# A change to a kernel

A Trainium2 kernel in Tile for eight cores. Each change is traced through the code before it is run; then its result is given, and at the end why.

## The inputs

From the reference program:

~~~python
kernel_name = 'mk_seq_postln_d1_jaxref_r4_b829c3'
~~~

The reference program's inputs, by name, type and shape, before any split over the cores:

~~~text
L0_attn_x: bfloat16 [8, 512, 256]
L0_attn_norm1_w: bfloat16 [256]
L0_attn_norm1_b: bfloat16 [256]
L0_attn_gate_w: bfloat16 [256, 512]
L0_attn_gate_b: bfloat16 [512]
L0_attn_state_w: bfloat16 [256, 256]
L0_attn_state_b: bfloat16 [256]
L0_attn_out_w: bfloat16 [256, 256]
L0_attn_out_b: bfloat16 [256]
L0_attn_norm2_w: bfloat16 [256]
L0_attn_norm2_b: bfloat16 [256]
L0_attn_mlp_w1: bfloat16 [256, 1024]
L0_attn_mlp_b1: bfloat16 [1024]
L0_attn_mlp_w2: bfloat16 [1024, 256]
L0_attn_mlp_b2: bfloat16 [256]
L0_ffn_ln_gamma: bfloat16 [256]
L0_ffn_ln_beta: bfloat16 [256]
L0_ffn_abel_w: bfloat16 [256, 256]
L0_ffn_abel_b: bfloat16 [256]
L0_ffn_moe_gate_w: bfloat16 [256, 8]
L0_ffn_moe_gate_b: bfloat16 [8]
L0_ffn_ew1: bfloat16 [8, 256, 512]
L0_ffn_eb1: bfloat16 [8, 512]
L0_ffn_ew2: bfloat16 [8, 512, 256]
L0_ffn_eb2: bfloat16 [8, 256]
L0_ffn_gens: bfloat16 [3, 256, 256]
L0_ffn_gc_w: bfloat16 [512, 1]
L0_ffn_gc_b: bfloat16 [1]
~~~

## The kernel

This version passes the check below.

~~~python
import math
from contextlib import ExitStack
import concourse.bass as bass
from concourse import mybir
from concourse.kernels.custom_comms.mesh import tile_mesh_allgather_device
from concourse.masks import make_identity
F32 = mybir.dt.float32
F32R = mybir.dt.float32r
BF = mybir.dt.bfloat16
I32 = mybir.dt.int32
ACT = mybir.ActivationFunctionType
OP = mybir.AluOpType
AX = mybir.AxisListType
EPS = 1e-5
NWARM = 15
CHUNKS = ((0,), (1, 2), (3,))
GROUPS = [list(range(8))]
def input_shard_spec():
    return {"L0_attn_x": (("core_a", "core_b", "hbm"), None, None)}
def run(*streams):
    live = [[g, n] for g, n in streams]
    while live:
        for s in list(live):
            for _ in range(s[1]):
                try:
                    next(s[0])
                except StopIteration:
                    live.remove(s)
                    break
def kernel(tc, ins, outs):
    nc = tc.nc
    I = {k.replace("L0_", ""): v for k, v in ins.items()}
    out = outs[0]
    V, S, G, T = nc.vector, nc.scalar, nc.gpsimd, nc.tensor
    with ExitStack() as st:
        const = st.enter_context(tc.sbuf_pool(name="const", bufs=1))
        work = st.enter_context(tc.sbuf_pool(name="work", bufs=2))
        psA = st.enter_context(tc.psum_pool(name="psA", bufs=3))
        psU = st.enter_context(tc.psum_pool(name="psU", bufs=3))
        psX = st.enter_context(tc.psum_pool(name="psX", bufs=1))
        psC = st.enter_context(tc.psum_pool(name="psC", bufs=1))
        def ct(name, shape, dt=F32):
            return const.tile(shape, dt, name=name, tag=name)
        def wt(name, shape, dt=F32, bufs=None, tag=None):
            return work.tile(shape, dt, name=name, tag=tag or name, bufs=bufs)
        def bank(pool, dt=F32, shape=(128, 2, 256)):
            tag = {id(psA): "A", id(psU): "U", id(psX): "X", id(psC): "C"}[id(pool)]
            return pool.tile(list(shape), dt, name="bank" + tag, tag=tag)
        xb = ct("xb", [128, 4, 256], BF)
        xsrc = I["attn_x"][0].rearrange("(t p) d -> p t d", p=128)
        nc.sync.dma_start(out=xb[:, 0:2, :], in_=xsrc[:, 0:2, :])
        nc.sync.dma_start(out=xb[:, 2:4, :], in_=xsrc[:, 2:4, :])
        sw_b = ct("sw_b", [128, 2, 256], BF)
        S.dma_start(out=sw_b[:], in_=I["attn_state_w"].rearrange("(k p) n -> p k n", p=128))
        cols = {}
        def vec_rows(name, keys, eng):
            t = ct(name, [64, 128], BF)
            r = 0
            for key, n in keys:
                src = I[key]
                src = src.rearrange("e (m p) -> (e m) p", p=128) if len(src.shape) == 2 else src.rearrange("(m p) -> m p", p=128)
                eng.dma_start(out=t[r:r + n, :], in_=src)
                cols[key] = (name, r)
                r += n
            return t, r
        vE, nE = vec_rows("vrowE", (("attn_norm1_w", 2), ("attn_norm1_b", 2), ("attn_gate_b", 4), ("attn_state_b", 2)), nc.sync)
        def wr(key, k, n):
            t = ct("w_" + key, [128, k, n], F32R)
            G.dma_start(out=t[:], in_=I[key].rearrange("(k p) n -> p k n", p=128))
            return t
        def wb(src, name, k, n, eng=nc.sync):
            t = ct("w_" + name, [128, k, n], BF)
            eng.dma_start(out=t[:], in_=src.rearrange("(k p) n -> p k n", p=128))
            return t
        gw_b = wb(I["attn_gate_w"], "gate_b16", 2, 512, S)
        idb = ct("idb", [128, 128], BF)
        make_identity(nc, idb[:])
        idf = ct("idf", [128, 128], F32)
        make_identity(nc, idf[:])
        state_w = ct("w_attn_state_w", [128, 2, 256], F32R)
        gate_w = ct("w_attn_gate_w", [128, 2, 512], F32R)
        out_w = ct("w_attn_out_w", [128, 2, 256], F32R)
        G.tensor_copy(gate_w[:, 0, :], gw_b[:, 0, :])
        G.tensor_copy(gate_w[:, 1, :], gw_b[:, 1, :])
        G.tensor_copy(state_w[:], sw_b[:])
        pid = nc.sync.partition_id()
        gi = nc.sync.snap(pid % 3)
        gh = nc.sync.snap((pid // 3) % 2)
        gen = ct("gen", [128, 2, 256], BF)
        for k in range(2):
            r0 = gh * 128 if k == 0 else 128 - gh * 128
            for q in range(2):
                c0 = gh * 128 if q == 0 else 128 - gh * 128
                nc.sync.dma_start(out=gen[:, k, q * 128:(q + 1) * 128],
                                  in_=I["ffn_gens"][bass.ds(gi, 1), bass.ds(r0, 128), bass.ds(c0, 128)].rearrange("o p n -> p (o n)"))
        ow_b = wb(I["attn_out_w"], "out_b16", 2, 256)
        G.tensor_copy(out_w[:], ow_b[:])
        brow = ct("brow", [2, 256], BF)
        nc.sync.dma_start(out=brow[0:1, :], in_=I["attn_out_b"].rearrange("(o n) -> o n", o=1))
        nc.sync.dma_start(out=brow[1:2, :], in_=I["attn_mlp_b2"].rearrange("(o n) -> o n", o=1))
        mlp_w1 = wb(I["attn_mlp_w1"], "mlp1", 2, 1024)
        vL, nL = vec_rows("vrowL", (("attn_norm2_w", 2), ("attn_norm2_b", 2), ("attn_mlp_b1", 8), ("ffn_ln_gamma", 2),
                                    ("ffn_ln_beta", 2), ("ffn_eb1", 32)), nc.sync)
        mlp_w2 = wb(I["attn_mlp_w2"], "mlp2", 8, 256)
        ew1 = ct("ew1", [128, 8, 2, 512], BF)
        ew2 = ct("ew2", [128, 8, 4, 256], BF)
        def ld_e1(e):
            nc.sync.dma_start(out=ew1[:, e:e + 2].rearrange("p e k n -> p (e k) n"), in_=I["ffn_ew1"][e:e + 2].rearrange("e (k p) n -> p (e k) n", p=128))
        def ld_e2(e):
            nc.sync.dma_start(out=ew2[:, e:e + 2].rearrange("p e k n -> p (e k) n"), in_=I["ffn_ew2"][e:e + 2].rearrange("e (k p) n -> p (e k) n", p=128))
        mg_b = wb(I["ffn_moe_gate_w"], "mg_b16", 2, 8)
        moe_gw = ct("moe_gw", [128, 2, 8], F32R)
        G.tensor_copy(moe_gw[:], mg_b[:])
        abel_w = wb(I["ffn_abel_w"], "abel", 2, 256)
        arow = ct("arow", [1, 264], BF)
        nc.sync.dma_start(out=arow[:, 256:264], in_=I["ffn_moe_gate_b"].rearrange("(o n) -> o n", o=1))
        nc.sync.dma_start(out=arow[:, 0:256], in_=I["ffn_abel_b"].rearrange("(o n) -> o n", o=1))
        ld_e1(0)
        eb2 = ct("eb2", [8, 256], BF)
        nc.sync.dma_start(out=eb2[:], in_=I["ffn_eb2"][:, :])
        gcw = ct("gcw", [128, 512], BF)
        nc.sync.dma_start(out=gcw[:], in_=I["ffn_gc_w"].rearrange("a b -> (a b)").rearrange("(o n) -> o n", o=1).to_broadcast([128, 512]))
        gcb = ct("gcb", [128, 1], BF)
        nc.sync.dma_start(out=gcb[:], in_=I["ffn_gc_b"].rearrange("(o n) -> o n", o=1).to_broadcast([128, 1]))
        ld_e2(0)
        for e in (2, 4, 6):
            ld_e1(e)
            ld_e2(e)
        ones = ct("ones", [2, 128], BF)
        V.memset(ones[:], 1.0)
        warm = ct("warm", [128, 1], F32)
        V.memset(warm[:], 0.0)
        epst = ct("epst", [128, 1], F32)
        V.memset(epst[:], EPS)
        def table(name, after):
            ld = S.preload_act_table_set(name)
            for a in after:
                tc.add_manual_dep(ld.ins, a.ins.name, mybir.DependencyInfo(mybir.DependencyClass.NoSync, mybir.DependencyReason.DATA), reason="table order")
            return ld
        def behind(inst, ld):
            tc.add_manual_dep(inst.ins, ld.ins.name, mybir.DependencyInfo(mybir.DependencyClass.NoSync, mybir.DependencyReason.DATA), reason="table order")
        ld0 = table("natural_log_exp_and_others", [])
        mhalf = ct("mhalf", [128, 4], F32)
        G.memset(mhalf[:], -0.5)
        om = ct("om", [128, 128], F32)
        V.memset(om[:], 1.0)
        wz = ct("wz", [128, 256], BF)
        V.memset(wz[:], 0.0)
        iota = ct("iota", [128, 8], F32)
        G.iota(iota[:], pattern=[[1, 8]], base=0, channel_multiplier=0, allow_small_or_imprecise_dtypes=True)
        vecs = {}
        def make_vec(name, rows, n):
            p = bank(psA, BF, (128, 64))
            T.transpose(p[:, :n], rows[:n, :], idb[:n, :n])
            v = ct("v" + name, [128, n], F32)
            V.tensor_copy(v[:], p[:, :n])
            vecs[name] = v
        def col(key, m, n=1):
            name, r = cols[key]
            return vecs[name][:, r + m:r + m + n]
        tab = [ld0]
        ldg = []
        def stats(mv, j, src, tag):
            bs = wt("bs" + tag, [128, 6], bufs=4)
            V.bn_stats(bs[:], src)
            V.bn_aggr(mv[:, j, :], bs[:])
        def rstd_of(mv, n, tag, act=False):
            rs = wt("rs" + tag, [128, n])
            if act:
                behind(S.activation(rs[:], mv[:, :, 1], ACT.Ln, bias=epst[:]), tab[-1])
                last = S.activation(rs[:], rs[:], ACT.Exp, scale=-0.5)
                if tag == "2":
                    ldg.append(table("gelu_and_others", [last]))
            else:
                V.tensor_scalar(rs[:], mv[:, :, 1], EPS, None, op0=OP.add)
                G.tensor_tensor(rs[:], rs[:], mhalf[:, 0:n], op=OP.pow)
            return rs
        def negmul(mv, rs, j, tag):
            t = wt("nm" + tag, [128, 1], bufs=4)
            V.scalar_tensor_tensor(t[:], mv[:, j, 0:1], -1.0, rs, op0=OP.mult, op1=OP.mult)
            return t
        ybuf = ct("ybuf", [128, 2, 512], F32R)
        def front():
            wp = bank(psC, shape=(128, 256))
            for _ in range(NWARM):
                T.matmul(wp[:], lhsT=wz[:, 0:128], rhs=wz[:], start=True, stop=True)
            xtp = bank(psA, BF, (128, 2, 512))
            for t in range(4):
                for f in range(2):
                    T.transpose(xtp[:, f, t * 128:(t + 1) * 128], xb[:, t, f * 128:(f + 1) * 128], idb[:])
            mv = wt("mv1", [128, 4, 2])
            for t in range(4):
                stats(mv, t, xb[:, t, :], "1")
            rs = rstd_of(mv, 4, "1", act=True)
            xT = wt("xT", [128, 2, 512], BF, bufs=1)
            for f in range(2):
                S.copy(xT[:, f, :], xtp[:, f, :])
            make_vec("vrowE", vE, nE)
            wneg = wt("wneg", [128, 2])
            jw = wt("jw", [128, 256], BF, bufs=1)
            for k in range(2):
                S.activation(jw[:], sw_b[:, k, :], ACT.Copy, scale=-1.0 / 256, accum_out=wneg[:, k:k + 1])
            vv = wt("vv", [128, 2, 2])
            V.tensor_tensor(vv[:, :, 0], col("attn_norm1_w", 0, 2), wneg[:], op=OP.mult)
            vhl = wt("vhl", [128, 2, 2], BF)
            V.tensor_copy(vhl[:, :, 0], vv[:, :, 0])
            V.tensor_tensor(vhl[:, :, 1], vv[:, :, 0], vhl[:, :, 0], op=OP.subtract)
            bw = wt("bw", [128, 2])
            V.tensor_tensor(bw[:], col("attn_norm1_b", 0, 2), wneg[:], op=OP.mult)
            V.scalar_tensor_tensor(vv[:, :, 1], col("attn_state_b", 0, 2), 1.0 / 256, bw[:], op0=OP.mult, op1=OP.subtract)
            scp = bank(psU, shape=(128, 2))
            for k in range(2):
                T.matmul(scp[:], lhsT=om[:], rhs=vv[:, k, :], start=k == 0, stop=k == 1)
            sc = wt("sc", [128, 2])
            V.tensor_copy(sc[:], scp[:])
            zrp = bank(psU, shape=(128, 4, 2))
            for t in range(4):
                for k in range(2):
                    T.matmul(zrp[:, t, :], lhsT=xT[:, k, t * 128:(t + 1) * 128], rhs=vhl[:, k, :], start=k == 0, stop=k == 1)
            zr = wt("zr", [128, 4])
            V.tensor_reduce(zr[:], zrp[:], axis=AX.X, op=OP.add)
            V.scalar_tensor_tensor(zr[:], mv[:, :, 0], sc[:, 0:1], zr[:], op0=OP.mult, op1=OP.subtract)
            V.tensor_tensor(zr[:], zr[:], rs[:], op=OP.mult)
            zc = wt("zc", [128, 4])
            V.tensor_scalar(zc[:], zr[:], sc[:, 1:2], 40.0, op0=OP.add, op1=OP.min)
            behind(S.activation(zc[:], zc[:], ACT.Exp), ld0)
            S.activation(zc[:], zc[:], ACT.Ln, bias=1.0)
            dd = wt("dd", [128, 2, 4])
            V.scalar_tensor_tensor(dd[:, 0, :], zr[:], sc[:, 1:2], zc[:], op0=OP.add, op1=OP.max)
            last = S.activation(dd[:, 1, :], dd[:, 0, :], ACT.Exp, scale=-1.0)
            lds = table("silu_and_others", [last])
            xn = wt("xn", [128, 4, 256], bufs=1)
            for t in range(4):
                if t != 1:
                    V.tensor_scalar(xn[:, t, :], xb[:, t, :], mv[:, t, 0:1], rs[:, t:t + 1], op0=OP.subtract, op1=OP.mult)
                else:
                    nm = negmul(mv, rs[:, t:t + 1], t, "1")
                    S.activation(xn[:, t, :], xb[:, t, :], ACT.Identity, bias=nm[:], scale=rs[:, t:t + 1])
            tps = [bank(psA, shape=(128, 512)) for _ in range(2)]
            xnT = wt("xnT", [128, 2, 512], F32R, bufs=1)
            for h in range(2):
                sl = slice(h * 256, h * 256 + 256)
                for f in range(2):
                    for t in (2 * h, 2 * h + 1):
                        T.transpose(tps[f][:, t * 128:(t + 1) * 128], xn[:, t, f * 128:(f + 1) * 128], idf[:])
                S.activation(xnT[:, 0, sl], tps[0][:, sl], ACT.Identity, bias=col("attn_norm1_b", 0), scale=col("attn_norm1_w", 0))
                V.tensor_scalar(xnT[:, 1, sl], tps[1][:, sl], col("attn_norm1_w", 1), col("attn_norm1_b", 1), op0=OP.mult, op1=OP.add)
            dlb, dAb = bank(psX, shape=(128, 512)), bank(psC, shape=(128, 512))
            for q, p in enumerate((dlb, dAb)):
                for t in range(4):
                    T.matmul(p[:, t * 128:(t + 1) * 128], lhsT=dd[:, q, t:t + 1].to_broadcast([128, 128]), rhs=idf[:], start=True, stop=True)
            yield
            dls = wt("dls", [128, 512], bufs=1)
            S.copy(dls[:], dlb[:])
            silus = []
            gt = wt("gt", [128, 2, 512], bufs=1)
            gg = wt("gg", [128, 2, 512], F32R, bufs=1)
            for m in range(4):
                gp = bank(psU, shape=(128, 512))
                for k in range(2):
                    T.matmul(gp[:], lhsT=gate_w[:, k, m * 128:(m + 1) * 128], rhs=xnT[:, k, :], start=k == 0, stop=k == 1)
                silus.append(S.activation((gt if m < 2 else gg)[:, m % 2, :], gp[:], ACT.Silu, bias=col("attn_gate_b", m)))
                behind(silus[-1], lds)
            xg = wt("xg", [128, 2, 512], F32R, bufs=1)
            for m in range(2):
                V.tensor_tensor(xg[:, m, :], xnT[:, m, :].bitcast(F32), gt[:, m, :], op=OP.mult)
            yield
            ups, bps = [], []
            for dst, src in ((ups, xg), (bps, gg)):
                for m in range(2):
                    p = bank(psU if len(ups) + len(bps) < 3 else psA, shape=(128, 512))
                    for k in range(2):
                        T.matmul(p[:], lhsT=state_w[:, k, m * 128:(m + 1) * 128], rhs=src[:, k, :], start=k == 0, stop=k == 1)
                    dst.append(p)
            tab.append(table("natural_log_exp_and_others", silus))
            yield
            v = wt("v", [128, 2, 512], bufs=1, tag="xn")
            ud = wt("ud", [128, 2, 512], bufs=1, tag="gt")
            for c, tl in enumerate(CHUNKS):
                a, b = tl[0] * 128, tl[-1] * 128 + 128
                sl = slice(a, b)
                for m in range(2):
                    V.scalar_tensor_tensor(ud[:, m, sl], ups[m][:, sl], col("attn_state_b", m), dls[:, sl], op0=OP.add, op1=OP.mult)
                for m in range(2):
                    V.scalar_tensor_tensor(v[:, m, sl], bps[m][:, sl], col("attn_state_b", m), ud[:, m, sl], op0=OP.add, op1=OP.mult)
                    init = 0.0 if c == 0 else ybuf[:, m, a - 1:a].bitcast(F32)
                    V.tensor_tensor_scan(ybuf[:, m, sl], dAb[:, sl], v[:, m, sl], init, op0=OP.mult, op1=OP.add)
                if c == 0:
                    make_vec("vrowL", vL, nL)
                yield
        st_ = [dict() for _ in CHUNKS]
        def x1_into(p, t, last):
            T.matmul(p, lhsT=idb[:], rhs=xb[:, t, :], start=True, stop=False)
            if not last:
                T.matmul(p, lhsT=idb[:], rhs=xb[:, t, :], start=False, stop=False)
            r = 1 if last else 2
            T.matmul(p, lhsT=ones[0:r, :], rhs=brow[0:r, :], start=False, stop=False)
            for k in range(2):
                T.matmul(p, lhsT=ybuf[:, k, t * 128:(t + 1) * 128], rhs=out_w[:, k, :], start=False, stop=last and k == 1)
        def normalize(dst, src, mv, rs, j, tag):
            if j % 2 == 0:
                V.tensor_scalar(dst, src, mv[:, j, 0:1], rs, op0=OP.subtract, op1=OP.mult)
            else:
                nm = negmul(mv, rs, j, tag)
                S.activation(dst, src, ACT.Identity, bias=nm[:], scale=rs)
        def pre(c):
            d, tl = st_[c], CHUNKS[c]
            n = len(tl)
            N = n * 128
            x1 = bank(psA, shape=(128, n, 256))
            mv = wt("mv2", [128, n, 2])
            for j in range(n):
                x1_into(x1[:, j, :], tl[j], True)
                stats(mv, j, x1[:, j, :], "2")
            rs = rstd_of(mv, n, "2", act=c == 0)
            yield
            x2 = wt("x2", [128, n, 256], BF, bufs=1)
            for j in range(n):
                normalize(x2[:, j, :], x1[:, j, :], mv, rs[:, j:j + 1], j, "2")
            tp = bank(psA, BF, (128, 2, N))
            for f in range(2):
                for j in range(n):
                    T.transpose(tp[:, f, j * 128:(j + 1) * 128], x2[:, j, f * 128:(f + 1) * 128], idb[:])
            yield
            x2T = wt("x2T", [128, 2, N], BF)
            S.activation(x2T[:, 0, :], tp[:, 0, :], ACT.Identity, bias=col("attn_norm2_b", 0), scale=col("attn_norm2_w", 0))
            V.tensor_scalar(x2T[:, 1, :], tp[:, 1, :], col("attn_norm2_w", 1), col("attn_norm2_b", 1), op0=OP.mult, op1=OP.add)
            yield
            hT = wt("hT", [128, 8, N], BF, bufs=1)
            q = 4 // n
            for h in range(8 // q):
                hp = bank(psA, shape=(128, q, N))
                for mm in range(q):
                    m = q * h + mm
                    for k in range(2):
                        T.matmul(hp[:, mm, :], lhsT=mlp_w1[:, k, m * 128:(m + 1) * 128], rhs=x2T[:, k, :], start=k == 0, stop=k == 1)
                for mm in range(q):
                    m = q * h + mm
                    behind(S.activation(hT[:, m, :], hp[:, mm, :], ACT.Gelu, bias=col("attn_mlp_b1", m)), ldg[0])
                yield
            s = bank(psA, shape=(128, n, 256))
            mv = wt("mv3", [128, n, 2])
            for j in range(n):
                x1_into(s[:, j, :], tl[j], False)
                for k in range(8):
                    T.matmul(s[:, j, :], lhsT=hT[:, k, j * 128:(j + 1) * 128], rhs=mlp_w2[:, k, :], start=False, stop=k == 7)
                stats(mv, j, s[:, j, :], "3")
                yield
            rs = wt("rs3", [128, 2, n])
            V.tensor_scalar(rs[:, 0, :], mv[:, :, 1], 1.0 + EPS, EPS * EPS, op0=OP.mult, op1=OP.add)
            V.tensor_scalar(rs[:, 1, :], mv[:, :, 1], EPS, None, op0=OP.add)
            for i in range(2):
                G.tensor_tensor(rs[:, i, :], rs[:, i, :], mhalf[:, 0:n], op=OP.pow)
            xf = wt("xf", [128, n, 256], bufs=1)
            for j in range(n):
                normalize(xf[:, j, :], s[:, j, :], mv, rs[:, 0, j:j + 1], j, "3")
            yield
            tp = bank(psA, shape=(128, 2, N))
            for f in range(2):
                for j in range(n):
                    T.transpose(tp[:, f, j * 128:(j + 1) * 128], xf[:, j, f * 128:(f + 1) * 128], idf[:])
            yield
            xfT = wt("xfT", [128, 2, N], F32R, bufs=1)
            xfb = wt("xfb", [128, 2, N], BF)
            for f in range(2):
                V.tensor_scalar(xfb[:, f, :], tp[:, f, :], col("ffn_ln_gamma", f), col("ffn_ln_beta", f), op0=OP.mult, op1=OP.add)
                S.activation(xfT[:, f, :], tp[:, f, :], ACT.Identity, bias=col("ffn_ln_beta", f), scale=col("ffn_ln_gamma", f))
            d.update(xfb=xfb)
            yield
            lp = bank(psA, shape=(128, n, 8))
            for j in range(n):
                T.matmul(lp[:, j, :], lhsT=ones[0:1, :], rhs=arow[:, 256:264], start=True, stop=False)
                for k in range(2):
                    T.matmul(lp[:, j, :], lhsT=xfT[:, k, j * 128:(j + 1) * 128], rhs=moe_gw[:, k, :], start=False, stop=k == 1)
            lg = wt("lg", [128, n, 8])
            V.tensor_copy(lg[:], lp[:])
            m8 = wt("m8", [128, n, 8])
            i8 = wt("i8", [128, n, 8], mybir.dt.uint32)
            for j in range(n):
                V.max(m8[:, j, :], lg[:, j, :])
                V.max_index(i8[:, j, :], m8[:, j, :], lg[:, j, :])
            w12 = wt("w12", [128, n, 2])
            V.tensor_tensor(w12[:, :, 0], m8[:, :, 0], m8[:, :, 1], op=OP.subtract)
            V.tensor_tensor(w12[:, :, 1], m8[:, :, 1], m8[:, :, 0], op=OP.subtract)
            S.activation(w12[:], w12[:], ACT.Tanh, scale=0.5)
            fi = wt("fi", [128, n, 2])
            V.tensor_copy(fi[:], i8[:, :, 0:2])
            V.tensor_scalar(w12[:], w12[:], 0.5, 0.5, op0=OP.mult, op1=OP.add)
            W = wt("W", [128, n, 8], BF)
            wa = wt("wa", [128, n, 2, 8])
            for j in range(n):
                for q2 in range(2):
                    V.tensor_scalar(wa[:, j, q2, :], iota[:], fi[:, j, q2:q2 + 1], w12[:, j, q2:q2 + 1], op0=OP.is_equal, op1=OP.mult)
            V.tensor_tensor(W[:], wa[:, :, 0, :], wa[:, :, 1, :], op=OP.add)
            yield
            wbc = wt("wbc", [128, 8, N], BF)
            wT = bank(psA, BF, (8, N))
            for j in range(n):
                T.transpose(wT[:, j * 128:(j + 1) * 128], W[:, j, :], idb[:])
            WT = wt("WT", [8, N], BF)
            V.tensor_copy(WT[:], wT[:])
            d.update(wbc=wbc, WT=WT)
            for e0 in range(0, 8, q):
                wp = bank(psA, shape=(128, q, N))
                for ee in range(q):
                    for j in range(n):
                        T.matmul(wp[:, ee, j * 128:(j + 1) * 128], lhsT=W[:, j, e0 + ee:e0 + ee + 1].to_broadcast([128, 128]),
                                 rhs=idb[:], start=True, stop=True)
                if e0 // q % 2 == 0:
                    V.tensor_copy(wbc[:, e0:e0 + q, :], wp[:])
                else:
                    S.copy(wbc[:, e0:e0 + q, :], wp[:])
                yield
            rs2 = wt("rs2", [128, n])
            irs = wt("irs", [128, n])
            V.reciprocal(irs[:], rs[:, 0, :])
            V.scalar_tensor_tensor(rs2[:], rs[:, 1, :], 2.0, irs[:], op0=OP.mult, op1=OP.mult)
            ap_ = bank(psA, shape=(128, n, 256))
            for j in range(n):
                T.matmul(ap_[:, j, :], lhsT=ones[0:1, :], rhs=arow[:, 0:256], start=True, stop=False)
                for k in range(2):
                    T.matmul(ap_[:, j, :], lhsT=xfb[:, k, j * 128:(j + 1) * 128], rhs=abel_w[:, k, :], start=False, stop=k == 1)
            ab = wt("ab", [128, n, 256])
            S.activation(ab[:], ap_[:], ACT.Gelu)
            yield
            abg = wt("abg", [128, n])
            junk = wt("junk", [128, 256], bufs=1)
            for j in range(n):
                V.scalar_tensor_tensor(junk[:], ab[:, j, :], 0.5, gcw[:, 0:256], op0=OP.mult, op1=OP.mult, accum_out=abg[:, j:j + 1])
            gb2 = wt("gb2", [128, n])
            V.scalar_tensor_tensor(gb2[:], gcb[:].to_broadcast([128, n]), 0.5, abg[:], op0=OP.mult, op1=OP.add)
            base = wt("base", [128, n, 256])
            for j in range(n):
                V.scalar_tensor_tensor(base[:, j, :], xf[:, j, :], rs2[:, j:j + 1], ab[:, j, :], op0=OP.mult, op1=OP.add)
            d.update(ab=ab, gb2=gb2, base=base)
            yield
        def experts(c):
            d, n = st_[c], len(CHUNKS[c])
            N = n * 128
            q = 4 // n
            def l1(e):
                h = wt("h", [128, 4, N], BF, bufs=3)
                for g in range(4 // q):
                    up = bank(psU, shape=(128, q, N))
                    for mm in range(q):
                        m = q * g + mm
                        for k in range(2):
                            T.matmul(up[:, mm, :], lhsT=ew1[:, e, k, m * 128:(m + 1) * 128], rhs=d["xfb"][:, k, :], start=k == 0, stop=k == 1)
                    for mm in range(q):
                        m = q * g + mm
                        S.activation(h[:, m, :], up[:, mm, :], ACT.Gelu, bias=col("ffn_eb1", 4 * e + m))
                return h
            def scale(e, h):
                hs = wt("hs", [128, 4, N], BF, bufs=3)
                V.tensor_tensor(hs[:], h[:], d["wbc"][:, e, :].unsqueeze(1).to_broadcast([128, 4, N]), op=OP.mult)
                return hs
            h = l1(0)
            yield
            for e in range(8):
                hs = scale(e, h)
                if e < 7:
                    h = l1(e + 1)
                    yield
                if e == 0:
                    acc = bank(psC, shape=(128, 2, N))
                    d["acc"] = acc
                    for m in range(2):
                        T.matmul(acc[:, m, :], lhsT=eb2[:, m * 128:(m + 1) * 128], rhs=d["WT"][:], start=m == 0, stop=False, skip_group_check=True)
                for m in range(2):
                    for k in range(4):
                        T.matmul(acc[:, m, :], lhsT=ew2[:, e, k, m * 128:(m + 1) * 128], rhs=hs[:, k, :], start=False,
                                 stop=e == 7 and k == 3, skip_group_check=True)
                yield
        def esb(name, dt=F32R, bufs=1):
            return work.tile([128, 2, 256], dt, name=name, tag=name, bufs=bufs)
        flip = [0]
        def ebank():
            flip[0] ^= 1
            return bank(psX if flip[0] or flip[0:] == [2] else psC)
        def eprod(lT, rr, pool=None):
            p = bank(pool) if pool is not None else ebank()
            for m in range(2):
                for k in range(2):
                    T.matmul(p[:, m, :], lhsT=lT[:, k, m * 128:(m + 1) * 128], rhs=rr[:, k, :], start=k == 0, stop=k == 1)
            return p
        def etrans(src, dst, pool=None):
            p = bank(pool) if pool is not None else ebank()
            s32 = src[:].bitcast(F32)
            for a in range(2):
                for b in range(2):
                    T.transpose(p[:, a, b * 128:(b + 1) * 128], s32[:, b, a * 128:(a + 1) * 128], idf[:])
            S.copy(dst[:], p[:])
        every = ct("every", [128, 8, 256], F32)
        def expm_mine():
            NS = 4
            q = 2.0 ** -NS
            cf = [1.0 / math.factorial(k) for k in range(8)]
            A = esb("eA")
            G.tensor_copy(A[:], gen[:])
            AT = esb("eAT")
            p = bank(psX, BF, (128, 2, 256))
            for a in range(2):
                for b in range(2):
                    T.transpose(p[:, a, b * 128:(b + 1) * 128], gen[:, b, a * 128:(a + 1) * 128], idb[:])
            S.copy(AT[:], p[:])
            kI = ct("kI", [128, 8, 128], F32R)
            for k, c in enumerate(cf):
                G.tensor_scalar(kI[:, k, :], idf[:], c * q if k % 4 == 1 else c, None, op0=OP.mult)
            B2, B2T, B3, B4T = (esb(n) for n in ("eB2", "eB2T", "eB3", "eB4T"))
            S.mul(B2[:], eprod(AT, A)[:], q * q)
            S.mul(B2T[:], eprod(A, AT)[:], q * q)
            S.mul(B3[:], eprod(AT, B2)[:], q)
            V.tensor_copy(B4T[:], eprod(B2, B2T)[:])
            yield
            def poly(pm, m, k0, first):
                for i, src in ((1, A), (2, B2), (3, B3)):
                    T.matmul(pm, lhsT=kI[:, k0 + i, :], rhs=src[:, m, :], start=first and i == 1, stop=False, skip_group_check=True)
                T.matmul(pm[:, m * 128:(m + 1) * 128], lhsT=kI[:, k0, :], rhs=kI[:, 0, :], start=False, stop=True, skip_group_check=True)
            Tm = esb("eT")
            p = ebank()
            for m in range(2):
                poly(p[:, m, :], m, 4, True)
            V.tensor_copy(Tm[:], p[:])
            yield
            E = esb("eE", bufs=2)
            p = ebank()
            for m in range(2):
                for k in range(2):
                    T.matmul(p[:, m, :], lhsT=B4T[:, k, m * 128:(m + 1) * 128], rhs=Tm[:, k, :], start=k == 0, stop=False, skip_group_check=True)
                poly(p[:, m, :], m, 0, False)
            V.tensor_copy(E[:], p[:])
            ET = esb("eET", bufs=2)
            etrans(E, ET)
            yield
            for i in range(NS - 1):
                p, pT = eprod(ET, E), eprod(E, ET)
                E, ET = esb("eE", bufs=2), esb("eET", bufs=2)
                V.tensor_copy(E[:], p[:])
                S.copy(ET[:], pT[:])
                yield
            p = ebank()
            fin = esb("eFin", F32)
            for k in range(2):
                T.matmul(p[:, 0, :], lhsT=ET[:, k, 0:128], rhs=E[:, k, :], start=k == 0, stop=k == 1)
            V.tensor_copy(fin[:, 0, :], p[:, 0, :])
            tile_mesh_allgather_device(tc, every[:], fin[:, 0, :], "R p f -> S p R f", replica_groups=GROUPS)
        R = ct("R", [128, 2, 258], F32R)
        def rot():
            Er = []
            for i in range(3):
                t = esb(("eB2", "eB2T", "eB3")[i])
                G.tensor_copy(t[:, 0, :], every[:, i, :])
                for q in range(2):
                    G.tensor_copy(t[:, 1, q * 128:(q + 1) * 128], every[:, i + 3, (1 - q) * 128:(2 - q) * 128])
                Er.append(t)
            yield
            E1T, E0T, M = esb("eA"), esb("eB4T"), esb("eT")
            etrans(Er[1], E1T, psX)
            yield
            etrans(Er[0], E0T, psX)
            yield
            V.tensor_copy(M[:], eprod(E1T, Er[2], psX)[:])
            yield
            p = eprod(E0T, M, psX)
            S.copy(R[:, :, 0:256], p[:])
            rg = wt("rg", [128, 2, 2])
            V.memset(rg[:], 0.0)
            jk = wt("junk", [128, 256], bufs=1)
            for k in range(2):
                V.scalar_tensor_tensor(jk[:], R[:, k, 0:256].bitcast(F32), 1.0, gcw[:, 256:512], op0=OP.mult, op1=OP.mult, accum_out=rg[:, k, 0:1])
            V.tensor_copy(R[:, :, 256:258], rg[:])
            yield
        def tail(c):
            d, tl = st_[c], CHUNKS[c]
            n = len(tl)
            N = n * 128
            mT = wt("mT", [128, 2, N], F32R, bufs=1)
            V.tensor_copy(mT[:, 0, :], d["acc"][:, 0, :])
            S.copy(mT[:, 1, :], d["acc"][:, 1, :])
            yield
            r = wt("r", [128, n, 256], bufs=1)
            th = wt("th", [128, n])
            mv = wt("mv5", [128, n, 2])
            for j in range(n):
                rp = bank(psX, shape=(128, 258)) if j == 0 else bank(psA, shape=(128, 258))
                for k in range(2):
                    T.matmul(rp[:], lhsT=mT[:, k, j * 128:(j + 1) * 128], rhs=R[:, k, :], start=k == 0, stop=k == 1)
                S.activation(th[:, j:j + 1], rp[:, 256:257], ACT.Tanh, bias=d["gb2"][:, j:j + 1], scale=0.5)
                V.tensor_tensor(r[:, j, :], rp[:, 0:256], d["ab"][:, j, :], op=OP.subtract)
                gq = wt("gq", [128, 1])
                V.tensor_scalar(gq[:], th[:, j:j + 1], 0.5, 0.5, op0=OP.mult, op1=OP.add)
                V.scalar_tensor_tensor(r[:, j, :], r[:, j, :], gq[:], d["base"][:, j, :], op0=OP.mult, op1=OP.add)
                stats(mv, j, r[:, j, :], "5")
                yield
            rs = rstd_of(mv, n, "5")
            o = wt("o", [128, n, 256], BF)
            for j in range(n):
                normalize(o[:, j, :], r[:, j, :], mv, rs[:, j:j + 1], j, "5")
            yield
            allo = ct(f"allo{c}", [128, 8, n * 256], BF)
            tile_mesh_allgather_device(tc, allo[:], o[:].rearrange("p t d -> p (t d)"), "R p f -> S p R f", replica_groups=GROUPS)
            for j in range(n):
                a = tl[j] * 128
                nc.sync.dma_start(out=out[:, a:a + 128, :].rearrange("r p d -> p r d"), in_=allo[:, :, j * 256:(j + 1) * 256])
            yield
        for g in (front(), pre(0), expm_mine(), pre(1), experts(0), rot(), tail(0), pre(2), experts(1), tail(1), experts(2), tail(2)):
            run((g, 1))
~~~

## The check

Each version is built for the chip and then run in the instruction-level simulator with its race detector on. The run must end, and the outputs must be finite and agree with the reference within bounds. A version can fail by a data race, a semaphore race, a deadlock, NaN or inf, wrong values, a read of memory that it has not written, or a refusal by the build. The simulator fills memory that was never written with NaN and refuses most reads of bytes that still belong to an earlier tile. Tile gives a tile its slot at its first write; tiles of one tag take their slots in the order in which the code first writes them, while other ready work may be reordered; a deadlock over slots is found when the kernel is built. The race detector takes semaphore waits and drains, with what follows from them, as order. Queue order serves between TensorE's matmuls and transposes, except in the row-tile case below; on another engine it does not order a compute instruction's write after an earlier compute instruction's read, whatever the distance. It also counts as data races, when nothing orders them, two engines on one PSUM bank and 32-partition quadrant, reads included; two matmuls from different row tiles of one tiling mode into one bank and quadrant; and two Pool instructions in which different Q7 cores both read or both write the same 16 partitions, the cores being counted from each operand's start partition. A wait on an engine's compute instruction covers its earlier compute instructions. Most reads of SBUF or PSUM bytes last written under another tensor's name are refused, padding included.

## Change 1, to the kernel above

~~~diff
--- before.py
+++ after.py
@@ -35,8 +35,9 @@
     with ExitStack() as st:
         const = st.enter_context(tc.sbuf_pool(name="const", bufs=1))
         work = st.enter_context(tc.sbuf_pool(name="work", bufs=2))
-        psA = st.enter_context(tc.psum_pool(name="psA", bufs=3))
-        psU = st.enter_context(tc.psum_pool(name="psU", bufs=3))
+        psA = st.enter_context(tc.psum_pool(name="psA", bufs=2))
+        psB = st.enter_context(tc.psum_pool(name="psB", bufs=2))
+        psU = st.enter_context(tc.psum_pool(name="psU", bufs=2))
         psX = st.enter_context(tc.psum_pool(name="psX", bufs=1))
         psC = st.enter_context(tc.psum_pool(name="psC", bufs=1))
         def ct(name, shape, dt=F32):
@@ -44,7 +45,7 @@
         def wt(name, shape, dt=F32, bufs=None, tag=None):
             return work.tile(shape, dt, name=name, tag=tag or name, bufs=bufs)
         def bank(pool, dt=F32, shape=(128, 2, 256)):
-            tag = {id(psA): "A", id(psU): "U", id(psX): "X", id(psC): "C"}[id(pool)]
+            tag = {id(psA): "A", id(psB): "B", id(psU): "U", id(psX): "X", id(psC): "C"}[id(pool)]
             return pool.tile(list(shape), dt, name="bank" + tag, tag=tag)
         xb = ct("xb", [128, 4, 256], BF)
         xsrc = I["attn_x"][0].rearrange("(t p) d -> p t d", p=128)
@@ -268,7 +269,7 @@
             ups, bps = [], []
             for dst, src in ((ups, xg), (bps, gg)):
                 for m in range(2):
-                    p = bank(psU if len(ups) + len(bps) < 3 else psA, shape=(128, 512))
+                    p = bank(psU if len(ups) < 2 else psB, shape=(128, 512))
                     for k in range(2):
                         T.matmul(p[:], lhsT=state_w[:, k, m * 128:(m + 1) * 128], rhs=src[:, k, :], start=k == 0, stop=k == 1)
                     dst.append(p)
@@ -307,7 +308,8 @@
             d, tl = st_[c], CHUNKS[c]
             n = len(tl)
             N = n * 128
-            x1 = bank(psA, shape=(128, n, 256))
+            pp = (psA, psB)[c % 2]
+            x1 = bank(pp, shape=(128, n, 256))
             mv = wt("mv2", [128, n, 2])
             for j in range(n):
                 x1_into(x1[:, j, :], tl[j], True)
@@ -317,7 +319,7 @@
             x2 = wt("x2", [128, n, 256], BF, bufs=1)
             for j in range(n):
                 normalize(x2[:, j, :], x1[:, j, :], mv, rs[:, j:j + 1], j, "2")
-            tp = bank(psA, BF, (128, 2, N))
+            tp = bank(pp, BF, (128, 2, N))
             for f in range(2):
                 for j in range(n):
                     T.transpose(tp[:, f, j * 128:(j + 1) * 128], x2[:, j, f * 128:(f + 1) * 128], idb[:])
@@ -329,7 +331,7 @@
             hT = wt("hT", [128, 8, N], BF, bufs=1)
             q = 4 // n
             for h in range(8 // q):
-                hp = bank(psA, shape=(128, q, N))
+                hp = bank(pp, shape=(128, q, N))
                 for mm in range(q):
                     m = q * h + mm
                     for k in range(2):
@@ -338,36 +340,36 @@
                     m = q * h + mm
                     behind(S.activation(hT[:, m, :], hp[:, mm, :], ACT.Gelu, bias=col("attn_mlp_b1", m)), ldg[0])
                 yield
-            s = bank(psA, shape=(128, n, 256))
-            mv = wt("mv3", [128, n, 2])
+            s = bank(pp, shape=(128, n, 256))
+            mv = wt("mv3%d" % c, [128, n, 2], bufs=1)
             for j in range(n):
                 x1_into(s[:, j, :], tl[j], False)
                 for k in range(8):
                     T.matmul(s[:, j, :], lhsT=hT[:, k, j * 128:(j + 1) * 128], rhs=mlp_w2[:, k, :], start=False, stop=k == 7)
                 stats(mv, j, s[:, j, :], "3")
                 yield
-            rs = wt("rs3", [128, 2, n])
+            rs = wt("rs3%d" % c, [128, 2, n], bufs=1)
             V.tensor_scalar(rs[:, 0, :], mv[:, :, 1], 1.0 + EPS, EPS * EPS, op0=OP.mult, op1=OP.add)
             V.tensor_scalar(rs[:, 1, :], mv[:, :, 1], EPS, None, op0=OP.add)
             for i in range(2):
                 G.tensor_tensor(rs[:, i, :], rs[:, i, :], mhalf[:, 0:n], op=OP.pow)
-            xf = wt("xf", [128, n, 256], bufs=1)
+            xf = wt("xf%d" % c, [128, n, 256], bufs=1)
             for j in range(n):
                 normalize(xf[:, j, :], s[:, j, :], mv, rs[:, 0, j:j + 1], j, "3")
             yield
-            tp = bank(psA, shape=(128, 2, N))
+            tp = bank(pp, shape=(128, 2, N))
             for f in range(2):
                 for j in range(n):
                     T.transpose(tp[:, f, j * 128:(j + 1) * 128], xf[:, j, f * 128:(f + 1) * 128], idf[:])
             yield
             xfT = wt("xfT", [128, 2, N], F32R, bufs=1)
-            xfb = wt("xfb", [128, 2, N], BF)
+            xfb = wt("xfb%d" % c, [128, 2, N], BF, bufs=1)
             for f in range(2):
                 V.tensor_scalar(xfb[:, f, :], tp[:, f, :], col("ffn_ln_gamma", f), col("ffn_ln_beta", f), op0=OP.mult, op1=OP.add)
                 S.activation(xfT[:, f, :], tp[:, f, :], ACT.Identity, bias=col("ffn_ln_beta", f), scale=col("ffn_ln_gamma", f))
             d.update(xfb=xfb)
             yield
-            lp = bank(psA, shape=(128, n, 8))
+            lp = bank(pp, shape=(128, n, 8))
             for j in range(n):
                 T.matmul(lp[:, j, :], lhsT=ones[0:1, :], rhs=arow[:, 256:264], start=True, stop=False)
                 for k in range(2):
@@ -393,15 +395,15 @@
                     V.tensor_scalar(wa[:, j, q2, :], iota[:], fi[:, j, q2:q2 + 1], w12[:, j, q2:q2 + 1], op0=OP.is_equal, op1=OP.mult)
             V.tensor_tensor(W[:], wa[:, :, 0, :], wa[:, :, 1, :], op=OP.add)
             yield
-            wbc = wt("wbc", [128, 8, N], BF)
-            wT = bank(psA, BF, (8, N))
+            wbc = wt("wbc%d" % c, [128, 8, N], BF, bufs=1)
+            wT = bank(pp, BF, (8, N))
             for j in range(n):
                 T.transpose(wT[:, j * 128:(j + 1) * 128], W[:, j, :], idb[:])
-            WT = wt("WT", [8, N], BF)
+            WT = wt("WT%d" % c, [8, N], BF, bufs=1)
             V.tensor_copy(WT[:], wT[:])
             d.update(wbc=wbc, WT=WT)
             for e0 in range(0, 8, q):
-                wp = bank(psA, shape=(128, q, N))
+                wp = bank(pp, shape=(128, q, N))
                 for ee in range(q):
                     for j in range(n):
                         T.matmul(wp[:, ee, j * 128:(j + 1) * 128], lhsT=W[:, j, e0 + ee:e0 + ee + 1].to_broadcast([128, 128]),
@@ -411,25 +413,25 @@
                 else:
                     S.copy(wbc[:, e0:e0 + q, :], wp[:])
                 yield
-            rs2 = wt("rs2", [128, n])
+            rs2 = wt("rs2%d" % c, [128, n], bufs=1)
             irs = wt("irs", [128, n])
             V.reciprocal(irs[:], rs[:, 0, :])
             V.scalar_tensor_tensor(rs2[:], rs[:, 1, :], 2.0, irs[:], op0=OP.mult, op1=OP.mult)
-            ap_ = bank(psA, shape=(128, n, 256))
+            ap_ = bank(pp, shape=(128, n, 256))
             for j in range(n):
                 T.matmul(ap_[:, j, :], lhsT=ones[0:1, :], rhs=arow[:, 0:256], start=True, stop=False)
                 for k in range(2):
                     T.matmul(ap_[:, j, :], lhsT=xfb[:, k, j * 128:(j + 1) * 128], rhs=abel_w[:, k, :], start=False, stop=k == 1)
-            ab = wt("ab", [128, n, 256])
+            ab = wt("ab%d" % c, [128, n, 256], bufs=1)
             S.activation(ab[:], ap_[:], ACT.Gelu)
             yield
-            abg = wt("abg", [128, n])
+            abg = wt("abg%d" % c, [128, n], bufs=1)
             junk = wt("junk", [128, 256], bufs=1)
             for j in range(n):
                 V.scalar_tensor_tensor(junk[:], ab[:, j, :], 0.5, gcw[:, 0:256], op0=OP.mult, op1=OP.mult, accum_out=abg[:, j:j + 1])
-            gb2 = wt("gb2", [128, n])
+            gb2 = wt("gb2%d" % c, [128, n], bufs=1)
             V.scalar_tensor_tensor(gb2[:], gcb[:].to_broadcast([128, n]), 0.5, abg[:], op0=OP.mult, op1=OP.add)
-            base = wt("base", [128, n, 256])
+            base = wt("base%d" % c, [128, n, 256], bufs=1)
             for j in range(n):
                 V.scalar_tensor_tensor(base[:, j, :], xf[:, j, :], rs2[:, j:j + 1], ab[:, j, :], op0=OP.mult, op1=OP.add)
             d.update(ab=ab, gb2=gb2, base=base)
@@ -473,10 +475,8 @@
                 yield
         def esb(name, dt=F32R, bufs=1):
             return work.tile([128, 2, 256], dt, name=name, tag=name, bufs=bufs)
-        flip = [0]
         def ebank():
-            flip[0] ^= 1
-            return bank(psX if flip[0] or flip[0:] == [2] else psC)
+            return bank(psX)
         def eprod(lT, rr, pool=None):
             p = bank(pool) if pool is not None else ebank()
             for m in range(2):
@@ -490,6 +490,9 @@
                 for b in range(2):
                     T.transpose(p[:, a, b * 128:(b + 1) * 128], s32[:, b, a * 128:(a + 1) * 128], idf[:])
             S.copy(dst[:], p[:])
+        def evac(dst, p, scale=1.0):
+            V.tensor_scalar(dst[:, 0, :], p[:, 0, :], scale, None, op0=OP.mult)
+            S.mul(dst[:, 1, :], p[:, 1, :], scale)
         every = ct("every", [128, 8, 256], F32)
         def expm_mine():
             NS = 4
@@ -507,10 +510,10 @@
             for k, c in enumerate(cf):
                 G.tensor_scalar(kI[:, k, :], idf[:], c * q if k % 4 == 1 else c, None, op0=OP.mult)
             B2, B2T, B3, B4T = (esb(n) for n in ("eB2", "eB2T", "eB3", "eB4T"))
-            S.mul(B2[:], eprod(AT, A)[:], q * q)
-            S.mul(B2T[:], eprod(A, AT)[:], q * q)
-            S.mul(B3[:], eprod(AT, B2)[:], q)
-            V.tensor_copy(B4T[:], eprod(B2, B2T)[:])
+            evac(B2, eprod(AT, A), q * q)
+            evac(B2T, eprod(A, AT), q * q)
+            evac(B3, eprod(AT, B2), q)
+            evac(B4T, eprod(B2, B2T))
             yield
             def poly(pm, m, k0, first):
                 for i, src in ((1, A), (2, B2), (3, B3)):
@@ -520,7 +523,7 @@
             p = ebank()
             for m in range(2):
                 poly(p[:, m, :], m, 4, True)
-            V.tensor_copy(Tm[:], p[:])
+            evac(Tm, p)
             yield
             E = esb("eE", bufs=2)
             p = ebank()
@@ -528,15 +531,15 @@
                 for k in range(2):
                     T.matmul(p[:, m, :], lhsT=B4T[:, k, m * 128:(m + 1) * 128], rhs=Tm[:, k, :], start=k == 0, stop=False, skip_group_check=True)
                 poly(p[:, m, :], m, 0, False)
-            V.tensor_copy(E[:], p[:])
+            evac(E, p)
             ET = esb("eET", bufs=2)
             etrans(E, ET)
             yield
             for i in range(NS - 1):
-                p, pT = eprod(ET, E), eprod(E, ET)
-                E, ET = esb("eE", bufs=2), esb("eET", bufs=2)
-                V.tensor_copy(E[:], p[:])
-                S.copy(ET[:], pT[:])
+                F, FT = esb("eE", bufs=2), esb("eET", bufs=2)
+                evac(F, eprod(ET, E))
+                evac(FT, eprod(E, ET))
+                E, ET = F, FT
                 yield
             p = ebank()
             fin = esb("eFin", F32)
@@ -582,7 +585,7 @@
             th = wt("th", [128, n])
             mv = wt("mv5", [128, n, 2])
             for j in range(n):
-                rp = bank(psX, shape=(128, 258)) if j == 0 else bank(psA, shape=(128, 258))
+                rp = bank(psX, shape=(128, 258))
                 for k in range(2):
                     T.matmul(rp[:], lhsT=mT[:, k, j * 128:(j + 1) * 128], rhs=R[:, k, :], start=k == 0, stop=k == 1)
                 S.activation(th[:, j:j + 1], rp[:, 256:257], ACT.Tanh, bias=d["gb2"][:, j:j + 1], scale=0.5)
@@ -603,5 +606,5 @@
                 a = tl[j] * 128
                 nc.sync.dma_start(out=out[:, a:a + 128, :].rearrange("r p d -> p r d"), in_=allo[:, :, j * 256:(j + 1) * 256])
             yield
-        for g in (front(), pre(0), expm_mine(), pre(1), experts(0), rot(), tail(0), pre(2), experts(1), tail(1), experts(2), tail(2)):
+        for g in (front(), pre(0), pre(1), expm_mine(), experts(0), pre(2), rot(), tail(0), experts(1), tail(1), experts(2), tail(2)):
             run((g, 1))
~~~

### Trace

1. The hunks in order.
 - Pools: psA 3→2 slots, new psB with 2, psU 3→2, psX and psC 1 each. `bank` learns tag "B".
 - `front`: `bank(psU if len(ups) < 2 else psB, ...)`.
 - `pre`: `pp = (psA, psB)[c % 2]` replaces psA for every bank. `mv3`, `rs3`, `xf`, `xfb`, `wbc`, `WT`, `rs2`, `ab`, `abg`, `gb2`, `base` get per-chunk tags with `bufs=1`.
 - `ebank` always returns psX.
 - New `evac` writes half 0 on VectorE and half 1 on ScalarE. It replaces whole-tile evacuations in `expm_mine`, whose squaring loop now uses `F, FT`.
 - `tail`: every `rp` comes from psX.
 - The generator order becomes front, pre0, pre1, expm, experts0, pre2, rot, tail0, experts1, tail1, experts2, tail2.

2. PSUM space: 2+2+2+1+1 = 8 slots. The largest tiles are `(128, 2, 256)` and `(128, 512)` F32, 2048 bytes, and `xtp` is 2×512 BF, also 2048 bytes. That is one bank each and exactly the eight banks.

3. SBUF space. `xf` was one slot of 2048 bytes and becomes 1024+2048+1024 = 4096. `xfb` was 2×1024 and becomes 512+1024+512, equal. `wbc` was 2×4096 and becomes 2048+4096+2048, equal; `ab`, `base` and `WT` balance likewise. The small tiles gain a padded slot each. Growth is about 2 KiB, against a listed footprint of roughly 198 KiB out of about 208; the allgather's own allocations are not printed.

4. Does any new tag collide? `"rs2%d"` gives rs20, rs21, rs22, while `rstd_of` with tag "2" makes "rs2". `"mv3%d"` gives mv30 to mv32, against mv1, mv2, mv5. `"gb2%d"` gives gb20 to gb22. All are distinct, and the old sharing of "rs2" between two uses disappears.

5. Can the smaller psA and psU starve in `front`? `run((g, 1))` exhausts each generator before the next, so code order is strictly sequential.
 - psA: `xtp` is drained by the two `S.copy` into `xT` before `make_vec("vrowE")`. Then the two `tps` fill both slots and are read by the `xnT` lines. `make_vec("vrowL")` comes after those reads.
 - psU: `scp` is copied to `sc` before `zrp` is needed beyond slot two; `zrp` is reduced. Then `gp` for m=0..3 rotates, each ending at its Silu.
 - `ups`: trips m=0, 1 see lengths 0 and 1, so psU. The `bps` trips see length 2, so psB. At `ups`, the last two `gp` already have their Silu in code.
 Four banks U, U, B, B stay live with `dAb` in psC through the three scan chunks, and the only bank wanted meanwhile is psA. No cycle here.

6. Can `pre` starve with two slots? For c=0, `x1` lasts to its `normalize`, then `tp` takes the other slot. `hp` for h=0..3 (n=1, q=4 gives two trips, h=0,1) is drained by Gelu. `s` lasts to the `xf` normalize, before the next `tp`. `lp`, `wT`, `wp`, `ap_` each have their reader before the slot is needed twice over. For c=1, psB first waits on `bps`, whose reads end in `front`. For c=2, psA follows pre0, long finished. Closed.

7. Do chunk results survive the new order? pre2 now precedes tail0. tail0 reads `d["ab"]`, `d["gb2"]`, `d["base"]`, `d["acc"]`. With two shared slots, chunk 2's `ab` would have waited for tail0's read, a later line; tags ab0, ab1, ab2 remove that. pre1 runs before experts0, which reads xfb0, wbc0, WT0, also separate. Tags still shared (`x2`, `hT`, `xfT`, `lg`, `W`, `irs`, `junk`) have their last read inside the same `pre`. `acc` sits alone in psC: written in experts0, read in tail0, and neither pre2 nor rot takes psC (rot passes `psX`). experts1's `acc` follows tail0.

8. psX with a single slot. In expm the `gen` transpose bank is drained by `S.copy(AT...)`. Then `evac(B2, eprod(AT, A), q * q)` makes, fills and drains one bank before the next `eprod`; the following three lines do the same. Formerly `p, pT = eprod(ET, E), eprod(E, ET)` held two; now `evac(F, eprod(ET, E))` finishes before `evac(FT, eprod(E, ET))`. `etrans` takes its bank after `evac(E, p)`. In tail1, `rp` at j=0 has its Tanh and subtract before j=1's matmul. All feasible.

9. `eE` and `eET` with two slots. Trip 0: E0 slot 0, F slot 1. Trip 1: F goes into slot 0, whose last reader is trip 0's `eprod(E, ET)`, earlier in code. Trip 2: slot 1, read last in trip 1. `fin` reads the final pair. Both products use the old `E, ET`, since reassignment follows them. The algebra is unchanged.

10. `evac`: VectorE reads `p[:, 0, :]` and ScalarE `p[:, 1, :]` of one bank, all quadrants. Is this a bank conflict? The Trainium skill's PSUM page says that two engines on one bank and quadrant collide even at disjoint columns. But both read one Tile tensor, and Tile's bank overlap tracking orders any same-bank pair of two engines within a tensor. The next psX tile waits for the release, which depends on both readers. Operands: F32 PSUM in, F32R SBUF out, immediate scalar, legal on both engines. Both halves are written before matmuls read them, and `eB2` gets `q * q` on both halves, so scaling is intact.

11. Activation tables: `ldg` is appended in pre0, before any `behind(..., ldg[0])`. Later functions are Gelu, Tanh, Identity and Copy; Exp and Ln occur only up to pre0's `rstd_of`. Moving expm later adds just copies and multiplies. The Trainium skill says that cheap functions such as copy and identity are in every set.

12. Collectives: all cores trace expm's allgather, then those of tail0, tail1, tail2, as before; `rot` still comes after it and reads `every`.

13. Weighing: no fault was met. The riskiest new access is the split read in `evac`, closed by Tile's same-tensor bank ordering; next is psX as the sole expm bank, closed by each `evac` draining before the next `eprod`. The forecast is that it passes, with the remaining doubt on unseen allgather allocations.

Verdict before the run: it passes the check (chance of passing: 88 in 100).

### Result

The version passed the check.

## Why change 1 passed

A near version deadlocked:

~~~text
concourse.bass_interp.DeadlockException: Deadlock detected!
Tile ab_1191 (needed by I-1192, InstActivation from kernel.py::426) is waiting for a slot of tag 'ab' (without tag= or offset=, a tile's tag is its name) of pool 'work' (bufs=2); all of that tag's slots are held by ab_517, ab_712.
Tile bankC_1553 (needed by I-1554, InstMatmult from kernel.py::470) is waiting for a slot of tag 'C' of pool 'psC' (bufs=1); all of that tag's slots are held by bankC_1307.
Tile mT_1478 (needed by I-1479, InstTensorCopy from kernel.py::581) is waiting for a slot of tag 'mT' (without tag= or offset=, a tile's tag is its name) of pool 'work' (bufs=1); all of that tag's slots are held by mT_1245.
[cut]
~~~

From that version to this one (the hunks that bear on the fault; 5 others are left out):

~~~diff
--- before.py
+++ after.py
@@ -423,14 +423,14 @@
                 for k in range(2):
                     T.matmul(ap_[:, j, :], lhsT=xfb[:, k, j * 128:(j + 1) * 128], rhs=abel_w[:, k, :], start=False, stop=k == 1)
-            ab = wt("ab", [128, n, 256])
+            ab = wt("ab%d" % c, [128, n, 256], bufs=1)
             S.activation(ab[:], ap_[:], ACT.Gelu)
             yield
-            abg = wt("abg", [128, n])
+            abg = wt("abg%d" % c, [128, n], bufs=1)
             junk = wt("junk", [128, 256], bufs=1)
             for j in range(n):
                 V.scalar_tensor_tensor(junk[:], ab[:, j, :], 0.5, gcw[:, 0:256], op0=OP.mult, op1=OP.mult, accum_out=abg[:, j:j + 1])
-            gb2 = wt("gb2", [128, n])
+            gb2 = wt("gb2%d" % c, [128, n], bufs=1)
             V.scalar_tensor_tensor(gb2[:], gcb[:].to_broadcast([128, n]), 0.5, abg[:], op0=OP.mult, op1=OP.add)
-            base = wt("base", [128, n, 256])
+            base = wt("base%d" % c, [128, n, 256], bufs=1)
             for j in range(n):
                 V.scalar_tensor_tensor(base[:, j, :], xf[:, j, :], rs2[:, j:j + 1], ab[:, j, :], op0=OP.mult, op1=OP.add)
~~~

The change runs `pre(2)` ahead of `rot()` and `tail(0)`, so chunk results must survive longer. The easiest place to break is `ab`, which `tail` reads through `d["ab"]`. The line that keeps it right is `ab = wt("ab%d" % c, [128, n, 256], bufs=1)`: chunk 2 writes its own tag and waits for no earlier chunk. `gb2` and `base`, also read in `tail`, have per-chunk tags too.

The near version had one tag with two slots. Its message names the pair: `ab_1191`, needed by the Gelu activation, waits while `ab_517` and `ab_712` hold both. The first slot is freed only by `tail(0)`.

Why `tail(0)` could not run ahead is cut from the message. Likely it goes through `junk`, `bufs=1`. Tiles of one tag are first written in code order, a rule stated with the check. Chunk 2's `junk` reads the waiting `ab`, and `rot`'s `jk` shares that tag, so it waits behind it. `R[:, :, 256:258]` then stays unwritten, and `tail(0)`'s matmuls need `R`. The waits for `mT_1478` and `bankC_1553` look like followers of this cycle.

In the kernel before the change `pre(2)` came after `tail(0)`, which protected the two-slot `ab`.

On a chip. No chip run of this version is shown, and a pass in the simulator leaves that open.

The trace in hindsight. The forecast was right. Step 7 decided it: it saw that chunk 2's `ab` would wait for a later read in `tail(0)`. It did not follow why `tail(0)` could not simply go first; it listed `junk` without noting that `rot` shares that tag.

Step 6 is false in "`hp` for h=0..3" for c=0: with n=1, q=4 there are 8 // 4 = 2 trips, h=0 and 1, as its own parenthesis says.

Step 3 is false for `rs2` in "gain a padded slot each": `rstd_of` keeps the two-slot tag "rs2", and rs20, rs21 and rs22 add three slots.

The pass settles the doubt over the allgather's unprinted allocations, on which steps 3 and 13 rested: the build found room.

To carry over. When a generator is moved ahead of the code that reads earlier chunks' tiles, count the live tiles of each shared tag at the new place, and follow every tag that the delayed reader's own inputs share with the moved code, here among others `ab` and `junk`.
